# A change to a kernel

A Trainium2 kernel in raw Bass for eight cores. Each change is traced through the code before it is run; then its result is given, and at the end why.

## The inputs

From the reference program:

~~~python
kernel_name = 'mk_seq_preln_d1_jaxref_2048_64ff3f'
~~~

The reference program's inputs, by name, type and shape, before any split over the cores:

~~~text
L0_attn_x: float32 [2, 4096, 2048]
L0_attn_Wqkv: float32 [2048, 6144]
L0_attn_bqkv: float32 [6144]
L0_attn_Wout: float32 [2048, 2048]
L0_attn_bout: float32 [2048]
L0_attn_slopes: float32 [16]
L0_ffn_w_gate: float32 [2048, 8]
L0_ffn_wi_0: float32 [8, 2048, 1024]
L0_ffn_wi_1: float32 [8, 2048, 1024]
L0_ffn_wo: float32 [8, 1024, 2048]
~~~

## The kernel

This version passes the check below. Parts that the changes do not touch are left out, as marked.

~~~python
import contextlib
import numpy as np
import ml_dtypes
import concourse.bass as bass
import concourse.mybir as mybir
from concourse.bass_utils import run_bass_kernel_spmd
F32 = mybir.dt.float32
BF16 = mybir.dt.bfloat16
U32 = mybir.dt.uint32
AF = mybir.ActivationFunctionType
ALU = mybir.AluOpType
P = 128
NT = 8
NPT = 24
NTT = NPT + NT
H = 16
NPAIR = 8
C = 2048
NCH = 16
NE = 8
M = 1024
NHC = 8
KB = 1024
KiB = 1024
NB = 23
NW = 10
NW2 = 4
NCONV = (NE - 1) * NW
BIG = 20000
NCR = 8 + 8 + 64 + 64 + NB + NB + 1 + 1 + 1 + NW
def build_program():
    nc = bass.Bass("TRN2", target_bir_lowering=False)
    stack = contextlib.ExitStack()
    def dram(name, shape, dtype, kind):
        return nc.dram_tensor(name, shape, dtype, kind=kind).ap()
    d_x = dram("xs", [KB, C], F32, "ExternalInput")
    d_xp = dram("xp", [NPT * P, C], F32, "ExternalInput")
    d_wkv = dram("wkv_im", [NPAIR, P, NCH * 512], F32, "ExternalInput")
    d_wq = dram("wq_im", [NPAIR, P, NCH * 256], F32, "ExternalInput")
    d_bkv = dram("bkv_im", [NPAIR, 512], F32, "ExternalInput")
    d_bq = dram("bq_im", [P, H], F32, "ExternalInput")
    d_wout = dram("wout", [C, C], F32, "ExternalInput")
    d_bout = dram("bout", [1, C], F32, "ExternalInput")
    d_slopes = dram("slopes", [1, H], F32, "ExternalInput")
    d_wg = dram("wg_im", [P, NCH * NE], F32, "ExternalInput")
    d_wffn = dram("wffn_im", [NE * NW * P, 2 * C], F32, "ExternalInput")
    d_sq = dram("c_sq", [P, 4 * P], BF16, "ExternalInput")
    d_pts = dram("c_pts", [P, 2 * (NPT + 1)], F32, "ExternalInput")
    d_wo32 = dram("wo32_im", [NE * NW2 * P, C], F32, "ExternalInput")
    d_tri = dram("c_tri2", [P, 2 * P], BF16, "ExternalInput")
    d_rt = dram("c_rt", [P, NCR], F32, "ExternalInput")
    d_zero = dram("c_zero", [P, C], F32, "ExternalInput")
    d_minit = dram("c_minit", [NE * KB + NB * P, 2], F32, "ExternalInput")
    d_y = dram("y", [KB + P, C], F32, "ExternalOutput")
    d_xn = dram("xnd", [KB + P, C], BF16, "Internal")
    d_meta = dram("metad", [NE * KB + NB * P, 2], F32, "Internal")
    d_wb = dram("wbd", [NCONV * P, 2 * C], BF16, "Internal")
    d_aT = dram("aTd", [NPAIR, P, 2 * KB], BF16, "Internal")
    B = 18 * KiB
    def at(name, shape, dtype, off):
        return nc.alloc_sbuf_tensor_at(name, shape, dtype, offset=B + off)
    s_xT = at("s_xT", [P, NTT * C], BF16, 0)
    s_wkv = at("s_wkv", [P, 2 * NCH * 512], BF16, 128 * KiB)
    s_wq = at("s_wq", [P, NCH * 256], BF16, 160 * KiB)
    s_aT = at("s_aT", [P, 2 * KB], BF16, 168 * KiB)
    s_xh0 = at("s_xh0", [P, C], BF16, 172 * KiB)
    s_xh1 = at("s_xh1", [P, C], BF16, 168 * KiB)
    s_xi01 = at("s_xi01", [P, 2 * C], F32, 144 * KiB)
    s_xi2 = at("s_xi2", [P, C], F32, 120 * KiB)
    s_wgf = at("s_wgf", [P, NCH * NE], F32, 160 * KiB)
    o = 176 * KiB
    def nxt(name, shape, dtype):
        nonlocal o
        h = at(name, shape, dtype, o)
        o += (int(np.prod(shape[1:])) * (2 if dtype == BF16 else 4) + 31) // 32 * 32
        return h
    s_qT = nxt("s_qT", [P, 2 * KB], BF16)
# ... lines 78 to 90 left out
    NKV = 6
    o_kv = o
    s_kv = nxt("s_kv", [P, NKV * 512], BF16)
    NKP = 4
# ... lines 95 to 108 left out
    s_xr0 = at("s_xr0", [P, C], F32, 152 * KiB)
    s_xr1 = at("s_xr1", [P, C], F32, 176 * KiB)
    s_xr2 = at("s_xr2", [P, C], F32, 144 * KiB)
    s_bout = at("s_bout", [P, C], F32, 160 * KiB)
    s_xn0 = at("s_xn0", [P, C], BF16, 172 * KiB)
    s_xn1 = at("s_xn1", [P, C], BF16, 92 * KiB)
    s_x2T = at("s_x2T", [P, 2 * C], BF16, o_kv)
    s_tri2 = at("s_tri2", [P, 2 * P], BF16, o_dec)
    s_rt = at("s_rt", [P, NCR], F32, o_bkv)
    r = o_bkv + KiB
    def nxr(name, shape, dtype):
        nonlocal r
        h = at(name, shape, dtype, r)
        r += (int(np.prod(shape[1:])) * (2 if dtype == BF16 else 4) + 31) // 32 * 32
        return h
    s_lgt = nxr("s_lgt", [P, NE], F32)
    s_max8 = nxr("s_max8", [P, NE], F32)
    s_idx8 = nxr("s_idx8", [P, NE], U32)
    s_idxf = nxr("s_idxf", [P, 2], F32)
    s_dx = nxr("s_dx", [P, 1], F32)
    s_den = nxr("s_den", [P, 1], F32)
    s_oh = nxr("s_oh", [P, 2 * NE], F32)
    s_ohs = nxr("s_ohs", [P, NE], BF16)
    s_rk = nxr("s_rk", [P, NE], F32)
    s_ohr = nxr("s_ohr", [P, 2 * NE], F32)
    s_pos = nxr("s_pos", [P, 2 * 2], U32)
    s_posf = nxr("s_posf", [P, 2], F32)
    s_meta = nxr("s_meta", [P, 2 * 4], F32)
    s_carry = nxr("s_carry", [P, NE], F32)
    s_cnt = nxr("s_cnt", [P, NE], F32)
    assert r <= o_bkv + 2 * KiB, r - o_bkv
    s_wo = at("s_wo", [P, 4 * 2 * C], BF16, 0)
    s_xg = at("s_xg", [P, 3 * C], BF16, 32 * KiB)
    s_xgT = at("s_xgT", [P, 2 * C], BF16, 44 * KiB)
    s_silu = at("s_silu", [P, 2 * KB], BF16, 52 * KiB)
    s_inter = at("s_inter", [P, 2 * KB], BF16, 56 * KiB)
    s_inT = at("s_inT", [P, 2 * KB], BF16, 60 * KiB)
    s_yb = at("s_yb", [P, 2 * C], F32, 64 * KiB)
    s_wi = at("s_wi", [P, 8 * 2 * C], BF16, 96 * KiB)
    r = 80 * KiB
    s_t64 = nxr("s_t64", [P, 64], F32)
    s_u64 = nxr("s_u64", [P, 64], F32)
    s_nb = nxr("s_nb", [P, NE], F32)
    s_end = nxr("s_end", [P, NE], F32)
    s_ge = nxr("s_ge", [P, NB * NE], F32)
    s_gn = nxr("s_gn", [P, NB * NE], F32)
    s_eb = nxr("s_eb", [P, NB + 1], F32)
    s_off = nxr("s_off", [P, NB], F32)
    s_row = nxr("s_row", [P, NB], F32)
    s_midx = nxr("s_midx", [P, NB], U32)
    s_chg = nxr("s_chg", [P, NB], F32)
    s_wr = nxr("s_wr", [P, NB], F32)
    s_widx = nxr("s_widx", [P, NB * NW], U32)
    s_wr2 = nxr("s_wr2", [P, NB], F32)
    s_widx2 = nxr("s_widx2", [P, NB * NW2], U32)
    s_mt = nxr("s_mt", [P, NB * 2], F32)
    assert r <= 92 * KiB, r
    q = 0
    def rtcols(n):
        nonlocal q
        q += n
        return s_rt[:, q - n:q]
    c_iota8, c_e1024, c_thr, c_pre = rtcols(8), rtcols(8), rtcols(64), rtcols(64)
    c_b, c_bp, c_p, c_pw, c_pw2, c_w128 = rtcols(NB), rtcols(NB), rtcols(1), rtcols(1), rtcols(1), rtcols(NW)
    def xr(tt):
        return (s_xr0, s_xr1, s_xr2)[tt % 3]
    def xn(tt):
        return s_xn1 if tt % 2 else s_xn0
    def piece(c):
        if c < 8:
            return s_wi[:, c * 2 * C:(c + 1) * 2 * C]
        if c < NW:
            return s_wo[:, (c - 8) * 2 * C:(c - 7) * 2 * C]
        return s_wo[:, (c - 6) * C:(c - 5) * C]
# ... lines 183 to 186 left out
    pbs = [stack.enter_context(nc.psum_tensor(f"pb{i}", [P, 512], F32)) for i in range(8)]
    def pbank(i, n=512):
        return pbs[i].ap()[:, 0:n]
    def pbankb(i, n):
        return pbs[i].ap().bitcast(BF16)[:, 0:n]
    def sem(name):
        return stack.enter_context(nc.semaphore(name))
    def semn(name, n=2):
        return [sem(name + str(i)) for i in range(n)]
    d_const, d_wkvl, d_wql, d_bkvl = sem("d_const"), semn("d_wkvl"), sem("d_wql"), sem("d_bkvl")
    d_xl, d_aTo, d_aTl, d_wo2l = semn("d_xl", 3), sem("d_aTo"), sem("d_aTl"), semn("d_wo2l", 16)
    d_boutl, d_xrl, d_x1o, d_xno = sem("d_boutl"), semn("d_xrl", 3), semn("d_x1o", 3), semn("d_xno")
    d_init, d_initp, d_rtl, d_cv, d_ms = sem("d_init"), sem("d_initp"), sem("d_rtl"), semn("d_cv"), semn("d_ms")
    d_mt, d_xg, d_w, d_sc = semn("d_mt", 4), semn("d_xg", 3), semn("d_w", NW + NW2), sem("d_sc")
    a_neg, a_con, a_dec, a_qrow, a_std, a_ln, a_te = (sem(n) for n in ("a_neg", "a_con", "a_dec", "a_qrow", "a_std", "a_ln", "a_te"))
    a_kp, a_kt, a_o, a_q = sem("a_kp"), sem("a_kt"), sem("a_o"), sem("a_q")
    a_dx, a_xt, a_sl, a_y = sem("a_dx"), sem("a_xt"), sem("a_sl"), sem("a_y")
    v_own, v_set, v_rs, v_dec = sem("v_own"), sem("v_set"), sem("v_rs"), sem("v_dec")
    v_agg, v_nmr, v_te, v_kv, v_s, v_sbf = (sem(n) for n in ("v_agg", "v_nmr", "v_te", "v_kv", "v_s", "v_sbf"))
    v_scm, v_qd, v_res, v_mx, v_oh, v_pos = (sem(n) for n in ("v_scm", "v_qd", "v_res", "v_mx", "v_oh", "v_pos"))
    v_midx, v_widx, v_xt, v_in, v_it, v_y = (sem(n) for n in ("v_midx", "v_widx", "v_xt", "v_in", "v_it", "v_y"))
    p_tp, p_kv, p_su, p_q, p_kt, p_sc, p_o = (sem(n) for n in ("p_tp", "p_kv", "p_su", "p_q", "p_kt", "p_sc", "p_o"))
    p_op, p_g, p_rk = sem("p_op"), sem("p_g"), sem("p_rk")
    p_xt, p_f1, p_it, p_f2 = sem("p_xt"), sem("p_f1"), sem("p_it"), sem("p_f2")
    g_xb = sem("g_xb")
    def xbuf(n):
        return n % 3 if n <= 26 else (n - 27) % 2
    def xprev(n):
        before = [m for m in range(n) if xbuf(m) == xbuf(n)]
        return before[-1] if before else None
    def xuse(n):
        return len([m for m in range(n + 1) if xbuf(m) == xbuf(n)])
    def xtile(n):
        b = xbuf(n)
        return s_xi2[:, :] if b == 2 else s_xi01[:, b * C:(b + 1) * C]
    def xhat(n):
        return s_xh1 if n % 2 else s_xh0
    def tbank(n):
        if n >= 28:
            return 7, 2
        return (4, 5) if n % 2 else (6, 7)
    def units(p):
        if p == 0:
            seq = []
            for t in range(NTT):
                seq.append(("kv", t))
                if t == 25:
                    seq += [("q", 0), ("q", 1)]
                if t == 29:
                    seq += [("q", 2), ("q", 3)]
            return seq
        return [("q", g) for g in range(4)] + [("kv", t) for t in range(NTT)]
    def slots_after(p, unit):
        kind, i = unit
        if kind == "kv":
            return [(p, i - NPT)] if i >= NPT else []
        return [(p - 1, 8 + i)] if p >= 1 else []
    QBANK = (7, 2, 7, 2)
    def kvstep(p, t):
        return NTT * p + t
    def su(p, t):
        return 31 * p + t
    def kvsl(s, a, b):
        base = (s % NKV) * 512
        return s_kv[:, base + a:base + b]
    def kpsl(m, hh):
        base = (m % NKP) * 256 + hh * P
        return s_kp[:, base:base + P]
    def in_slot(j, lag):
        c = j - lag
        return c if 0 <= c < NT else None
    OPBANK = ((0, 1), (3, 7))
    def sync_program(sp):
        def load_x(n):
            if xprev(n) is not None:
                sp.wait_ge(a_ln, xprev(n) + 1)
            src = d_xp[n * P:(n + 1) * P, :] if n < NPT else d_x[(n - NPT) * P:(n - NPT + 1) * P, :]
            sp.dma_start(out=xtile(n), in_=src).then_inc(d_xl[xbuf(n)], 16)
# ... lines 265 to 269 left out
        for n in range(1, NTT):
            load_x(n)
        sp.dma_start(out=d_y[KB:KB + P, :], in_=d_zero).then_inc(d_init, 16)
        sp.dma_start(out=d_meta, in_=d_minit).then_inc(d_init, 16)
        for p in range(1, NPAIR):
            sp.wait_ge(v_kv, NTT * p)
# ... lines 276 to 284 left out
        def load_xr(tt):
            sp.dma_start(out=xr(tt)[:, :], in_=d_x[tt * P:(tt + 1) * P, :]).then_inc(d_xrl[tt % 3], 16)
# ... lines 287 to 295 left out
        for tt in range(NT):
# ... lines 297 to 300 left out
            sp.wait_ge(v_res, 2 * (tt + 1))
            sp.dma_start(out=d_y[rows, :], in_=xr(tt)[:, :]).then_inc(d_x1o[tt % 3], 16)
            sp.wait_ge(a_ln, NTT + tt + 1)
            sp.dma_start(out=d_xn[rows, :], in_=xn(tt)[:, :]).then_inc(d_xno[tt % 2], 16)
    def pool_program(po):
        def load_wkv(p):
            if p == 1:
                po.wait_ge(a_ln, NTT)
            elif p >= 2:
                po.wait_ge(p_kv, NTT * (p - 1))
            for hf in range(2):
                dst = s_wkv[:, (p % 2) * 8192 + hf * 4096:(p % 2) * 8192 + (hf + 1) * 4096]
                po.dma_start(out=dst, in_=d_wkv[p, :, hf * 4096:(hf + 1) * 4096]).then_inc(d_wkvl[hf], 16)
        def load_wq(p):
            if p == 0:
                po.wait_ge(v_set, 2)
            else:
                po.wait_ge(p_q, 4 * p)
            po.dma_start(out=s_wq[:], in_=d_wq[p]).then_inc(d_wql, 16)
        def convert(i):
            if i >= 2:
                po.wait_ge(d_cv[i % 2], 16 * (i // 2))
            po.dma_start(out=d_wb[i * P:(i + 1) * P, :], in_=d_wffn[(NW + i) * P:(NW + i + 1) * P, :]).then_inc(d_cv[i % 2], 16)
        load_wkv(0)
        load_wq(0)
        po.dma_start(out=d_xn[KB:KB + P, :], in_=d_zero).then_inc(d_initp, 16)
        for i in range(6):
            po.wait_ge(a_ln, 8 + 4 * i)
# ... lines 329 to 338 left out
            po.wait_ge(p_kv, kvstep(NPAIR - 1, h) + 1)
            po.dma_start(out=s_wo2[:, h * C:(h + 1) * C], in_=d_wout[h * P:(h + 1) * P, :]).then_inc(d_wo2l[h], 16)
        po.wait_ge(p_kv, NTT * NPAIR)
        def load_first(c):
            src = d_wffn[c * P:(c + 1) * P, :] if c < NW else d_wo32[(c - NW) * P:(c - NW + 1) * P, :]
            po.dma_start(out=piece(c), in_=src).then_inc(d_w[c], 16)
        def scatter_meta(tt):
            par = tt % 2
            po.wait_ge(v_pos, tt + 1)
            for k in range(2):
                po.indirect_dma_start(
                    d_meta, bass.IndirectOffsetOnAxis(ap=s_pos[:, 2 * par + k:2 * par + k + 1], axis=0),
                    s_meta[:, 4 * par + 2 * k:4 * par + 2 * k + 2], None).then_inc(d_ms[par], 16)
        def add_bout(tt):
            po.wait_ge(d_xrl[tt % 3], 16 * (tt // 3 + 1))
            po.tensor_tensor(xr(tt)[:, :], xr(tt)[:, :], s_bout[:], ALU.add).then_inc(g_xb, 1)
        for c in range(6):
            load_first(c)
        po.wait_ge(d_boutl, 16)
        po.wait_ge(d_init, 32)
        po.wait_ge(d_initp, 16)
        for tt in range(NT):
            add_bout(tt)
            if tt >= 3:
                scatter_meta(tt - 3)
        po.wait_ge(d_x1o[2], 32)
        po.wait_ge(a_ln, NTT + 6)
        load_first(6)
        scatter_meta(NT - 3)
        po.wait_ge(d_x1o[0], 48)
        po.wait_ge(a_ln, NTT + 7)
        load_first(7)
        scatter_meta(NT - 2)
        scatter_meta(NT - 1)
        def gather_meta(b):
            po.indirect_dma_start(s_mt[:, 2 * b:2 * b + 2], None, d_meta,
                                  bass.IndirectOffsetOnAxis(ap=s_midx[:, b:b + 1], axis=0)).then_inc(d_mt[b % 4], 16)
        def tokens(b):
            return bass.IndirectOffsetOnAxis(ap=s_mt[:].bitcast(U32)[:, 2 * b:2 * b + 1], axis=0)
        def gather_x(b):
            po.wait_ge(d_mt[b % 4], 16 * (b // 4 + 1))
            if b >= 3:
                po.wait_ge(p_xt, 2 * (b - 2))
            po.indirect_dma_start(s_xg[:, (b % 3) * C:(b % 3 + 1) * C], None, d_xn, tokens(b)).then_inc(d_xg[b % 3], 16)
        def gather_w2(b, i):
            po.indirect_dma_start(piece(NW + i), None, d_wo32,
                                  bass.IndirectOffsetOnAxis(ap=s_widx2[:, b * NW2 + i:b * NW2 + i + 1], axis=0),
                                  bounds_check=last_row2, oob_is_err=False).then_inc(d_w[NW + i], 16)
        def gather_w(b, c):
            po.indirect_dma_start(piece(c), None, d_wb,
                                  bass.IndirectOffsetOnAxis(ap=s_widx[:, b * NW + c:b * NW + c + 1], axis=0),
                                  bounds_check=last_row, oob_is_err=False).then_inc(d_w[c], 16)
        def scatter_y(b):
            po.wait_ge(a_y, 2 * (b + 1))
            po.wait_ge(v_y, 2 * (b + 1))
            if b >= 1:
                po.wait_ge(d_sc, 16 * b)
            po.indirect_dma_start(d_y, tokens(b), s_yb[:, (b % 2) * C:(b % 2 + 1) * C], None,
                                  compute_op=ALU.add).then_inc(d_sc, 16)
        po.wait_ge(v_midx, 1)
        po.wait_ge(d_ms[0], 16 * NT)
        po.wait_ge(d_ms[1], 16 * NT)
        for b in range(4):
            gather_meta(b)
        po.wait_ge(d_xno[0], 64)
        po.wait_ge(d_xno[1], 64)
        gather_x(0)
        gather_x(1)
        po.wait_ge(p_op, 2 * NT)
        for c in range(8, NW + NW2):
            load_first(c)
        last_row = po.to_reg(NCONV * P - 1)
        last_row2 = po.to_reg(NE * NW2 * P - 1)
        po.wait_ge(v_widx, 2)
        for par in range(2):
# ... lines 414 to 417 left out
        for b in range(NB):
# ... lines 419 to 421 left out
                gather_meta(b + 4)
            if b + 1 < NB:
                for c in range(8):
                    po.wait_ge(p_f1, 8 * b + c + 1)
                    gather_w(b + 1, c)
            if b >= 1:
                for c in range(8, NW):
                    po.wait_ge(p_f2, 8 * (b - 1) + 2 * (c - 7))
                    gather_w(b, c)
                for i in range(NW2):
                    po.wait_ge(p_f2, 8 * (b - 1) + 5 + i)
                    gather_w2(b, i)
                scatter_y(b - 1)
        scatter_y(NB - 1)
        po.wait_ge(d_sc, 16 * NB)
    def scalar_program(act):
        act.wait_ge(v_set, 3)
        for t in range(NPT + 1):
            act.activation(s_rs[:, t * H:(t + 1) * H], s_negs[:], AF.Exp, scale=s_pts[:, t:t + 1]).then_inc(a_con, 1)
        act.activation(s_dcoef[:], s_negs[:], AF.Exp, scale=float(P)).then_inc(a_con, 1)
        def exp_qrow(p):
            for hh in range(2):
                act.activation(s_qrow[:, hh * P:(hh + 1) * P], c_iota, AF.Exp,
                               scale=s_negs[:, 2 * p + hh:2 * p + hh + 1]).then_inc(a_qrow, 1)
        def exp_decay(p):
            if p >= 1:
                act.wait_ge(v_scm, NT * p)
            for hh in range(2):
                act.activation(s_dec[:, hh * P:(hh + 1) * P], c_diff, AF.Exp,
                               scale=s_negs[:, 2 * p + hh:2 * p + hh + 1]).then_inc(a_dec, 1)
        exp_qrow(0)
        exp_decay(0)
        def std(n, par):
            act.wait_ge(v_agg, n + 1)
            act.activation(s_rstd[:, par:par + 1], s_aggr[:, 2 * par + 1:2 * par + 2], AF.Sqrt, bias=s_eps[:]).then_inc(a_std, 1)
        def apply(n, src, dst, par):
            act.wait_ge(v_nmr, n + 1)
            if n >= 2:
                act.wait_ge(p_tp, 2 * (n - 1))
            act.activation(dst, src, AF.Identity, bias=s_nmr[:, par:par + 1], scale=s_rstd[:, par:par + 1]).then_inc(a_ln, 1)
        def evict_t(n):
            act.wait_ge(p_tp, 2 * n + 1)
            act.copy(s_xT[:, n * C:n * C + KB], pbankb(tbank(n)[0], KB)).then_inc(a_te, 1)
        def first_norm(n):
            apply(n, xtile(n), xhat(n)[:, :], n % 2)
        def kprime(p, t):
            s, m = kvstep(p, t), su(p, t)
            act.wait_ge(v_kv, s + 1)
            if p == 0 and t == 0:
                act.wait_ge(v_rs, 1)
            if m >= NKP:
                act.wait_ge(p_su, m - NKP + 1)
            col = min(t, NPT) * H + 2 * p
            act.activation(kpsl(m, 0), kvsl(s, 0, P), AF.Identity, scale=s_rs[:, col:col + 1])
            act.activation(kpsl(m, 1), kvsl(s, P, 2 * P), AF.Identity, scale=s_rs[:, col + 1:col + 2]).then_inc(a_kp, 1)
        def slot(p, j):
            c = in_slot(j, 2)
# ... lines 479 to 485 left out
            if c is not None:
# ... lines 487 to 492 left out
                dst = s_aT[:].rearrange("p (h t) -> p h t", h=2)[:, :, c * P:(c + 1) * P]
                act.copy(dst, pbank(6, 256).rearrange("p (h t) -> p h t", h=2)).then_inc(a_o, 1)
        def evict_q(p, g):
            q = 4 * p + g
            half, hh = g // 2, g % 2
            act.wait_ge(p_q, q + 1)
            if p >= 1:
                act.wait_ge(p_sc, NT * (p - 1) + 4 * (half + 1))
            dst = s_qT[:, hh * KB + half * 512:hh * KB + (half + 1) * 512]
            act.activation(dst, pbank(QBANK[g]), AF.Identity, bias=s_bq[:, 2 * p + hh:2 * p + hh + 1]).then_inc(a_q, 1)
        std(0, 0)
        first_norm(0)
# ... lines 505 to 537 left out
        def evict_t2(tt):
            n = NTT + tt
            act.wait_ge(p_tp, 2 * n + 1)
            act.copy(s_x2T[:, (tt % 2) * C:(tt % 2) * C + KB], pbankb(4, KB)).then_inc(a_te, 1)
        def gate_exp(tt):
            act.wait_ge(v_mx, tt + 1)
            act.activation(s_dx[:], s_max8[:, 0:1], AF.Exp, bias=s_max8[:, 1:2], scale=-1.0).then_inc(a_dx, 1)
        for tt in range(NT):
            n, par = NTT + tt, tt % 2
# ... lines 547 to 555 left out
        gate_exp(NT - 1)
        def evict_x(b):
            act.wait_ge(p_xt, 2 * b + 1)
            act.copy(s_xgT[:, (b % 2) * C:(b % 2) * C + KB], pbankb(6, KB)).then_inc(a_xt, 1)
        def silu(b):
            par = b % 2
            act.wait_ge(p_f1, 8 * (b + 1))
            if b >= 2:
                act.wait_ge(v_in, 2 * (b - 1))
            for i in range(2):
                act.activation(s_silu[:, par * KB + i * 512:par * KB + (i + 1) * 512], pbank(i), AF.Silu).then_inc(a_sl, 1)
        def evict_y(b, half):
            par = b % 2
            act.wait_ge(p_f2, 8 * b + 4 * half + 4)
            if half == 0 and b >= 2:
                act.wait_ge(d_sc, 16 * (b - 1))
            y0 = par * C + half * KB
            act.activation(s_yb[:, y0:y0 + 512], pbank(4), AF.Copy, scale=s_mt[:, 2 * b + 1:2 * b + 2]).then_inc(a_y, 1)
        evict_x(0)
        for b in range(NB):
            silu(b)
            if b >= 1:
                evict_y(b - 1, 0)
            if b + 1 < NB:
                evict_x(b + 1)
            if b >= 1:
                evict_y(b - 1, 1)
        evict_y(NB - 1, 0)
        evict_y(NB - 1, 1)
    def vector_program(ve):
        own = 0
        def then_own(inst):
            nonlocal own
            own += 1
            inst.then_inc(v_own, 1)
        ve.memset(s_eps[:], 1e-5).then_inc(v_set, 1)
        ve.wait_ge(d_const, 5 * 16)
        ve.tensor_copy(s_wg[:], s_wgf[:]).then_inc(v_set, 1)
        ve.tensor_scalar(s_negs[:], s_slo[:], -1.0, None, ALU.mult).then_inc(v_set, 1)
        def stats(n, xsl, par):
            stt = s_stat[:, par * 24:par * 24 + 24]
            for q in range(4):
                then_own(ve.bn_stats(stt[:, 6 * q:6 * q + 6], xsl[:, 512 * q:512 * (q + 1)]))
            ve.wait_ge(v_own, own)
            if n >= 2:
                ve.wait_ge(a_ln, n - 1)
            ve.bn_aggr(s_aggr[:, par * 2:par * 2 + 2], stt).then_inc(v_agg, 1)
        def scales(n, par):
            rst = s_rstd[:, par:par + 1]
            ve.wait_ge(a_std, n + 1)
            then_own(ve.reciprocal(rst, rst))
            ve.wait_ge(v_own, own)
            ve.tensor_scalar(s_nmr[:, par:par + 1], s_aggr[:, 2 * par:2 * par + 1], rst, -1.0, ALU.mult, ALU.mult).then_inc(v_nmr, 1)
        def first_stats(n):
            ve.wait_ge(d_xl[xbuf(n)], 16 * xuse(n))
            stats(n, xtile(n), n % 2)
        def evict_t(n):
            ve.wait_ge(p_tp, 2 * n + 2)
            ve.tensor_copy(s_xT[:, n * C + KB:(n + 1) * C], pbankb(tbank(n)[1], KB)).then_inc(v_te, 1)
        def evict_kv(p, t):
# ... lines 616 to 620 left out
            if u >= 0:
# ... lines 622 to 624 left out
                else:
                    ve.wait_ge(p_o, NT * up + ut - NPT + 1)
            ve.tensor_tensor(kvsl(s, 0, 512), pbank(s % 2), s_bkv[:], ALU.add).then_inc(v_kv, 1)
        def mask_decay(p):
            ve.wait_ge(a_dec, 2 * (p + 1))
            ve.tensor_tensor(s_dec[:].rearrange("p (h t) -> p h t", h=2), s_dec[:].rearrange("p (h t) -> p h t", h=2),
                             c_tri.unsqueeze(1).broadcast_to([P, 2, P]), ALU.mult).then_inc(v_dec, 1)
        def first_state(p):
            k = NT * p
            ve.wait_ge(p_su, su(p, NPT))
            if p >= 1:
                ve.wait_ge(v_sbf, k)
                ve.wait_ge(p_o, k - 3)
            ve.tensor_copy(s_S[:], pbank(2, 256)).then_inc(v_s, 1)
            ve.tensor_copy(s_Sbf[:, (k % 4) * 256:(k % 4 + 1) * 256], pbank(2, 256)).then_inc(v_sbf, 1)
        def slot(p, j):
            c = in_slot(j, 2)
# ... lines 642 to 657 left out
            if c is not None:
# ... lines 659 to 662 left out
                if k >= 2:
                    ve.wait_ge(p_o, k - 1)
                ve.tensor_tensor(s_scm[:, (k % 2) * 256:(k % 2 + 1) * 256], pbank(5, 256), s_dec[:], ALU.mult).then_inc(v_scm, 1)
        def evict_q(p, g):
            q = 4 * p + g
            half, hh = g // 2, g % 2
            ve.wait_ge(a_q, q + 1)
            if g == 0:
                ve.wait_ge(a_qrow, 2 * (p + 1))
            if p >= 1:
                ve.wait_ge(p_o, NT * (p - 1) + 4 * (half + 1))
            dst = s_qdT[:, hh * KB + half * 512:hh * KB + (half + 1) * 512]
            row = s_qrow[:, hh * P:(hh + 1) * P].unsqueeze(1).broadcast_to([P, 4, P])
            ve.scalar_tensor_tensor(dst.rearrange("p (c t) -> p c t", c=4), pbank(QBANK[g]).rearrange("p (c t) -> p c t", c=4),
                                    s_bq[:, 2 * p + hh:2 * p + hh + 1], row, ALU.add, ALU.mult).then_inc(v_qd, 1)
        first_stats(0)
        scales(0, 0)
# ... lines 680 to 689 left out
        mask = s_pts[:, NPT + 1:].unsqueeze(2).broadcast_to([P, NPT + 1, H])
        ve.tensor_tensor(rs3, rs3, mask, ALU.mult).then_inc(v_rs, 1)
        mask_decay(0)
        for p in range(NPAIR):
# ... lines 694 to 719 left out
        def residual(tt, half):
            ve.wait_ge(p_op, 2 * tt + half + 1)
            if half == 0:
                ve.wait_ge(g_xb, tt + 1)
            for b in range(2):
                cs = slice(half * KB + b * 512, half * KB + (b + 1) * 512)
                res = ve.tensor_tensor(xr(tt)[:, cs], pbank(OPBANK[half][b]), xr(tt)[:, cs], ALU.add)
            res.then_inc(v_res, 1)
        def evict_t2(tt):
            n = NTT + tt
            ve.wait_ge(p_tp, 2 * n + 2)
            ve.tensor_copy(s_x2T[:, (tt % 2) * C + KB:(tt % 2 + 1) * C], pbankb(5, KB)).then_inc(v_te, 1)
        def chain(inst):
            then_own(inst)
            ve.wait_ge(v_own, own)
        oh3 = s_oh[:].rearrange("p (k e) -> p k e", k=2)
        ohr3 = s_ohr[:].rearrange("p (k e) -> p k e", k=2)
        def top2(tt):
            par = tt % 2
            ve.wait_ge(p_g, tt + 1)
            chain(ve.tensor_copy(s_lgt[:], pbank(6, NE)))
            if tt >= 1:
                ve.wait_ge(a_dx, tt)
            ve.max(s_max8[:], s_lgt[:]).then_inc(v_mx, 1)
            ve.wait_ge(v_mx, tt + 1)
            chain(ve.max_index(s_idx8[:], s_max8[:], s_lgt[:]))
            chain(ve.tensor_copy(s_idxf[:], s_idx8[:, 0:2]))
            if tt == 0:
                ve.wait_ge(d_rtl, 32)
                then_own(ve.tensor_copy(s_carry[:], c_e1024))
            for k in range(2):
                then_own(ve.tensor_scalar(oh3[:, k, :], c_iota8, s_idxf[:, k:k + 1], None, ALU.is_equal))
            ve.wait_ge(v_own, own)
            ve.tensor_tensor(s_ohs[:], oh3[:, 0, :], oh3[:, 1, :], ALU.add).then_inc(v_oh, 1)
            ve.wait_ge(a_dx, tt + 1)
            chain(ve.tensor_scalar(s_den[:], s_dx[:], 1.0, None, ALU.add))
            if tt >= 2:
                ve.wait_ge(d_ms[par], 32 * (tt // 2))
            w1, w2 = s_meta[:, 4 * par + 1:4 * par + 2], s_meta[:, 4 * par + 3:4 * par + 4]
            chain(ve.reciprocal(w1, s_den[:]))
            then_own(ve.tensor_mul(w2, s_dx[:], w1))
            for k in range(2):
                tok = s_meta[:].bitcast(U32)[:, 4 * par + 2 * k:4 * par + 2 * k + 1]
                then_own(ve.tensor_scalar(tok, c_p, float(tt * P), None, ALU.add))
            ve.wait_ge(p_rk, tt + 1)
            chain(ve.tensor_tensor(s_rk[:], pbank(2)[:, 0:NE], s_carry[:], ALU.add))
            then_own(ve.tensor_tensor(s_carry[:], pbank(2)[:, NE:2 * NE], s_carry[:], ALU.add))
            chain(ve.tensor_tensor(ohr3, oh3, s_rk[:].unsqueeze(1).broadcast_to([P, 2, NE]), ALU.mult))
            chain(ve.tensor_reduce(s_posf[:], ohr3, mybir.AxisListType.X, ALU.add))
            ve.tensor_copy(s_pos[:, 2 * par:2 * par + 2], s_posf[:]).then_inc(v_pos, 1)
        for tt in range(NT):
            n, par = NTT + tt, tt % 2
            residual(tt, 0)
            if tt >= 2:
                top2(tt - 2)
            residual(tt, 1)
# ... lines 776 to 787 left out
        AX = mybir.AxisListType.X
# ... lines 789 to 799 left out
        chain(ve.tensor_tensor(gn3, ge3, s_nb[:].unsqueeze(1).broadcast_to([P, NB, NE]), ALU.mult))
        chain(ve.tensor_reduce(s_off[:], gn3, AX, ALU.add))
        chain(ve.scalar_tensor_tensor(s_row[:], s_eb[:, 1:NB + 1], float(KB), c_bp, ALU.mult, ALU.add))
        ve.scalar_tensor_tensor(s_midx[:], s_off[:], -float(P), s_row[:], ALU.mult, ALU.add).then_inc(v_midx, 1)
        then_own(ve.tensor_tensor(s_chg[:], s_eb[:, 1:NB + 1], s_eb[:, 0:NB], ALU.is_gt))
        chain(ve.tensor_scalar(s_wr[:], s_eb[:, 1:NB + 1], float(NW * P), c_pw, ALU.mult, ALU.add))
        chain(ve.scalar_tensor_tensor(s_wr[:], s_chg[:], -float(BIG), s_wr[:], ALU.mult, ALU.add))
        ve.tensor_tensor(s_widx[:].rearrange("p (b c) -> p b c", c=NW), s_wr[:].unsqueeze(2).broadcast_to([P, NB, NW]),
                         c_w128.unsqueeze(1).broadcast_to([P, NB, NW]), ALU.add).then_inc(v_widx, 1)
        chain(ve.tensor_scalar(s_wr2[:], s_eb[:, 1:NB + 1], float(NW2 * P), c_pw2, ALU.mult, ALU.add))
        chain(ve.scalar_tensor_tensor(s_wr2[:], s_chg[:], -float(BIG), s_wr2[:], ALU.mult, ALU.add))
        ve.tensor_tensor(s_widx2[:].rearrange("p (b c) -> p b c", c=NW2), s_wr2[:].unsqueeze(2).broadcast_to([P, NB, NW2]),
                         c_w128[:, 0:NW2].unsqueeze(1).broadcast_to([P, NB, NW2]), ALU.add).then_inc(v_widx, 1)
        def evict_x(b):
            ve.wait_ge(p_xt, 2 * b + 2)
            ve.tensor_copy(s_xgT[:, (b % 2) * C + KB:(b % 2 + 1) * C], pbankb(7, KB)).then_inc(v_xt, 1)
        def product(b):
            par = b % 2
            for i in range(2):
                sl = slice(par * KB + i * 512, par * KB + (i + 1) * 512)
                ve.wait_ge(a_sl, 2 * b + i + 1)
                ve.tensor_tensor(s_inter[:, sl], s_silu[:, sl], pbank(2 + i), ALU.mult).then_inc(v_in, 1)
        def evict_i(b):
            ve.wait_ge(p_it, b + 1)
            ve.tensor_copy(s_inT[:, (b % 2) * KB:(b % 2 + 1) * KB], pbankb(0, KB)).then_inc(v_it, 1)
        def evict_y(b, half):
            par = b % 2
            ve.wait_ge(p_f2, 8 * b + 4 * half + 4)
            if half == 0:
                ve.wait_ge(d_mt[b % 4], 16 * (b // 4 + 1))
                if b >= 2:
                    ve.wait_ge(d_sc, 16 * (b - 1))
            y0 = par * C + half * KB + 512
            ve.tensor_scalar(s_yb[:, y0:y0 + 512], pbank(5), s_mt[:, 2 * b + 1:2 * b + 2], None, ALU.mult).then_inc(v_y, 1)
        evict_x(0)
        for b in range(NB):
            product(b)
            if b >= 1:
                evict_y(b - 1, 0)
            if b + 1 < NB:
                evict_x(b + 1)
            evict_i(b)
            if b >= 1:
                evict_y(b - 1, 1)
        evict_y(NB - 1, 0)
        evict_y(NB - 1, 1)
    def tensor_program(te):
        te.wait_ge(d_const, 5 * 16)
        def transposes(n, banks, src):
            te.wait_ge(a_ln, n + 1)
            for i in range(2):
                for q in range(8):
                    ch = 8 * i + q
                    tp = te.transpose(pbankb(banks[i], KB)[:, q * P:(q + 1) * P], src[:, ch * P:(ch + 1) * P], c_ident)
                tp.then_inc(p_tp, 1)
        def first_transposes(n):
            if n >= 28:
                te.wait_ge(v_qd, 2)
            prev = n - 1 if n >= 29 else n - 2
            if prev >= 0:
                te.wait_ge(a_te, prev + 1)
                te.wait_ge(v_te, prev + 1)
            transposes(n, tbank(n), xhat(n))
# ... lines 863 to 876 left out
        def state(p, t):
            s, m = kvstep(p, t), su(p, t)
            te.wait_ge(a_kp, m + 1)
            if t == 0 and p >= 1:
                te.wait_ge(v_sbf, NT * (p - 1) + 1)
                te.wait_ge(v_qd, 4 * p + 4)
            for hh in range(2):
                mm = te.matmul(pbank(2)[:, hh * P:(hh + 1) * P], kpsl(m, hh), kvsl(s, 256 + hh * P, 256 + (hh + 1) * P),
                               start=(t == 0 and hh == 0), stop=(t == NPT - 1), skip_group_check=True)
            mm.then_inc(p_su, 1)
        def slot(p, j):
            c = in_slot(j, 2)
            if c is not None:
# ... lines 890 to 899 left out
                if c < NT - 1:
                    m = su(p, NPT + c)
                    te.wait_ge(a_kp, m + 1)
                    te.wait_ge(v_s, k + 1 if c else k)
                    for hh in range(2):
                        mm = te.matmul(pbank(3)[:, hh * P:(hh + 1) * P], kpsl(m, hh), kvsl(s, 256 + hh * P, 256 + (hh + 1) * P),
# ... lines 906 to 974 left out
        def transposes2(tt):
            n = NTT + tt
            te.wait_ge(a_te, n)
            te.wait_ge(v_te, n)
            transposes(n, (4, 5), xn(tt))
        def gate(tt):
            n = NTT + tt
            te.wait_ge(a_te, n + 1)
            te.wait_ge(v_te, n + 1)
            if tt >= 1:
                te.wait_ge(v_oh, tt)
            for ch in range(NCH):
                mm = te.matmul(pbank(6, NE), s_x2T[:, (tt % 2) * C + ch * P:(tt % 2) * C + (ch + 1) * P],
                               s_wg[:, ch * NE:(ch + 1) * NE], start=(ch == 0), stop=(ch == NCH - 1))
            mm.then_inc(p_g, 1)
        def rank(tt):
            if tt == 0:
                te.wait_ge(d_rtl, 32)
            te.wait_ge(v_oh, tt + 1)
            if tt >= 1:
                te.wait_ge(v_pos, tt)
            te.matmul(pbank(2)[:, 0:NE], s_tri2[:, 0:P], s_ohs[:], start=True, stop=True, skip_group_check=True)
            te.matmul(pbank(2)[:, NE:2 * NE], s_tri2[:, P:2 * P], s_ohs[:], start=False, stop=True,
                      skip_group_check=True).then_inc(p_rk, 1)
# ... lines 999 to 1023 left out
        for tt in range(NT):
# ... lines 1025 to 1041 left out
        def transposes_x(b):
            te.wait_ge(d_xg[b % 3], 16 * (b // 3 + 1))
            if b >= 1:
                te.wait_ge(a_xt, b)
                te.wait_ge(v_xt, b)
            for i in range(2):
                for q in range(8):
                    ch = 8 * i + q
                    tp = te.transpose(pbankb(6 + i, KB)[:, q * P:(q + 1) * P],
                                      s_xg[:, (b % 3) * C + ch * P:(b % 3) * C + (ch + 1) * P], c_ident)
                tp.then_inc(p_xt, 1)
        def transposes_i(b):
            te.wait_ge(v_in, 2 * (b + 1))
            for hc in range(NHC):
                tp = te.transpose(pbankb(0, KB)[:, hc * P:(hc + 1) * P],
                                  s_inter[:, (b % 2) * KB + hc * P:(b % 2) * KB + (hc + 1) * P], c_ident)
            tp.then_inc(p_it, 1)
        def ffn1(b):
# ... lines 1060 to 1064 left out
            for ch in range(NCH):
                c = ch // 2
                if ch % 2 == 0:
                    te.wait_ge(d_w[c], 16 * (b + 1))
                lhs = s_xgT[:, (b % 2) * C + ch * P:(b % 2) * C + (ch + 1) * P]
                for i in range(4):
# ... lines 1071 to 1074 left out
        def ffn2(b, half):
            te.wait_ge(v_it, b + 1)
            if 2 * b + half >= 1:
                te.wait_ge(a_y, 2 * b + half)
                te.wait_ge(v_y, 2 * b + half)
            for hc in range(NHC):
                c = 8 + hc // 4 if half == 0 else NW + hc // 2
                if hc % (2 if half else 4) == 0:
                    te.wait_ge(d_w[c], 16 * (b + 1))
                lhs = s_inT[:, (b % 2) * KB + hc * P:(b % 2) * KB + (hc + 1) * P]
                for i in range(2):
# ... lines 1086 to 1108 left out
_PROG_CACHE = {}
def _get_program():
    if "prog" not in _PROG_CACHE:
        _PROG_CACHE["prog"] = build_program()
    return _PROG_CACHE["prog"]
def make_in_maps(L0_attn_x, L0_attn_Wqkv, L0_attn_bqkv, L0_attn_Wout, L0_attn_bout,
# ... lines 1115 to 1135 left out
    diff = (jj[None, :] - jj[:, None]) * tri
    sq = np.concatenate([np.eye(P, dtype=f32), diff, tri, np.broadcast_to(jj[None, :], (P, P))], axis=1)
    sq = np.ascontiguousarray(sq.astype(ml_dtypes.bfloat16))
    tri2 = np.concatenate([(jj[:, None] < jj[None, :]).astype(f32), np.ones((P, P), f32)], axis=1)
    tri2 = np.ascontiguousarray(tri2.astype(ml_dtypes.bfloat16))
    w1 = np.concatenate([wi0, wi1], axis=2).reshape(NE, 8, 2, P, C).transpose(0, 1, 3, 2, 4).reshape(NE, 8, P, 2 * C)
    w2 = wo[:, :, 0:KB].reshape(NE, 2, 4, P, KB).transpose(0, 1, 3, 2, 4).reshape(NE, 2, P, 2 * C)
    wo32_im = np.ascontiguousarray(wo[:, :, KB:].reshape(NE, 4, 2, P, KB).transpose(0, 1, 3, 2, 4).reshape(NE * NW2 * P, C))
    wffn_im = np.ascontiguousarray(np.concatenate([w1, w2], axis=1).reshape(NE * NW * P, 2 * C))
    e8 = np.arange(NE, dtype=f32)
    thr = np.broadcast_to(P * e8[None, :], (NE, NE)).copy()
    thr[0, 0] = -1.0
    pre = (e8[None, :] <= e8[:, None]).astype(f32)
    row = np.concatenate([e8, KB * e8, thr.reshape(-1), pre.reshape(-1), np.arange(NB, dtype=f32)])
    rt = np.concatenate([np.broadcast_to(row[None, :], (P, row.size)),
                         P * np.arange(NB, dtype=f32)[None, :] + jj[:, None],
                         jj[:, None], jj[:, None] - NW * P + BIG, jj[:, None] + BIG,
                         np.broadcast_to(P * np.arange(NW, dtype=f32)[None, :], (P, NW))], axis=1)
    rt = np.ascontiguousarray(rt.astype(f32))
    zero = np.zeros((P, C), f32)
    minit = np.zeros((NE * KB + NB * P, 2), f32)
    minit[:, 0] = (KB + np.arange(NE * KB + NB * P) % P).astype(np.uint32).view(f32)
    in_maps = []
    for r in range(8):
        b, s = r // 4, r % 4
        xp = np.zeros((NPT * P, C), f32)
        if s > 0:
            xp[NPT * P - s * KB:] = x[b, 0:s].reshape(s * KB, C)
        pts = np.zeros((P, 2 * (NPT + 1)), f32)
        for pt in range(NPT - s * 8, NPT):
            pts[:, pt] = (P - jj) + P * (NPT - 1 - pt)
            pts[:, NPT + 1 + pt] = 1.0
        pts[:, NPT] = P - jj
        pts[:, 2 * NPT + 1] = 1.0
        in_maps.append({
# ... lines 1171 to 1174 left out
            "slopes": slopes, "wg_im": wg_im, "wffn_im": wffn_im,
            "c_sq": sq, "c_pts": pts, "wo32_im": wo32_im, "c_tri2": tri2, "c_rt": rt, "c_zero": zero, "c_minit": minit,
        })
    return in_maps
def kernel(L0_attn_x, L0_attn_Wqkv, L0_attn_bqkv, L0_attn_Wout, L0_attn_bout,
           L0_attn_slopes, L0_ffn_w_gate, L0_ffn_wi_0, L0_ffn_wi_1, L0_ffn_wo):
    nc = _get_program()
    in_maps = make_in_maps(L0_attn_x, L0_attn_Wqkv, L0_attn_bqkv, L0_attn_Wout, L0_attn_bout,
                           L0_attn_slopes, L0_ffn_w_gate, L0_ffn_wi_0, L0_ffn_wi_1, L0_ffn_wo)
    res = run_bass_kernel_spmd(nc, in_maps, core_ids=list(range(8)))
    shards = [res.results[r]["y"][:KB] for r in range(8)]
    out = np.stack(shards, axis=0).reshape(2, 4 * KB, C).astype(np.float32)
    return out
~~~

## The check

Each version is built for the chip and then run in the instruction-level simulator with its race detector on. The run must end, and the outputs must be finite and agree with the reference within bounds. A version can fail by a data race, a semaphore race, a deadlock, NaN or inf, wrong values, a read of memory that it has not written, or a refusal by the build. The simulator fills memory that was never written with NaN and refuses most reads of bytes that still belong to an earlier tile.

## Change 1, to the kernel above

~~~diff
--- before.py
+++ after.py
@@ -27,6 +27,8 @@
 NW2 = 4
 NCONV = (NE - 1) * NW
 BIG = 20000
+NMT = 4
+NYB = 3
 NCR = 8 + 8 + 64 + 64 + NB + NB + 1 + 1 + 1 + NW
 def build_program():
     nc = bass.Bass("TRN2", target_bir_lowering=False)
@@ -50,10 +52,10 @@
     d_tri = dram("c_tri2", [P, 2 * P], BF16, "ExternalInput")
     d_rt = dram("c_rt", [P, NCR], F32, "ExternalInput")
     d_zero = dram("c_zero", [P, C], F32, "ExternalInput")
-    d_minit = dram("c_minit", [NE * KB + NB * P, 2], F32, "ExternalInput")
+    d_minit = dram("c_minit", [NE * KB + NB * P, NMT], F32, "ExternalInput")
     d_y = dram("y", [KB + P, C], F32, "ExternalOutput")
     d_xn = dram("xnd", [KB + P, C], BF16, "Internal")
-    d_meta = dram("metad", [NE * KB + NB * P, 2], F32, "Internal")
+    d_meta = dram("metad", [NE * KB + NB * P, NMT], F32, "Internal")
     d_wb = dram("wbd", [NCONV * P, 2 * C], BF16, "Internal")
     d_aT = dram("aTd", [NPAIR, P, 2 * KB], BF16, "Internal")
     B = 18 * KiB
@@ -133,7 +135,9 @@
     s_ohr = nxr("s_ohr", [P, 2 * NE], F32)
     s_pos = nxr("s_pos", [P, 2 * 2], U32)
     s_posf = nxr("s_posf", [P, 2], F32)
-    s_meta = nxr("s_meta", [P, 2 * 4], F32)
+    s_meta = nxr("s_meta", [P, 2 * 2 * NMT], F32)
+    s_sec = nxr("s_sec", [P, 1], F32)
+    s_tok = nxr("s_tok", [P, 2], F32)
     s_carry = nxr("s_carry", [P, NE], F32)
     s_cnt = nxr("s_cnt", [P, NE], F32)
     assert r <= o_bkv + 2 * KiB, r - o_bkv
@@ -143,7 +147,7 @@
     s_silu = at("s_silu", [P, 2 * KB], BF16, 52 * KiB)
     s_inter = at("s_inter", [P, 2 * KB], BF16, 56 * KiB)
     s_inT = at("s_inT", [P, 2 * KB], BF16, 60 * KiB)
-    s_yb = at("s_yb", [P, 2 * C], F32, 64 * KiB)
+    s_yb = at("s_yb", [P, NYB * C], F32, 160 * KiB)
     s_wi = at("s_wi", [P, 8 * 2 * C], BF16, 96 * KiB)
     r = 80 * KiB
     s_t64 = nxr("s_t64", [P, 64], F32)
@@ -161,7 +165,7 @@
     s_widx = nxr("s_widx", [P, NB * NW], U32)
     s_wr2 = nxr("s_wr2", [P, NB], F32)
     s_widx2 = nxr("s_widx2", [P, NB * NW2], U32)
-    s_mt = nxr("s_mt", [P, NB * 2], F32)
+    s_mt = nxr("s_mt", [P, NB * NMT], F32)
     assert r <= 92 * KiB, r
     q = 0
     def rtcols(n):
@@ -197,7 +201,7 @@
     d_xl, d_aTo, d_aTl, d_wo2l = semn("d_xl", 3), sem("d_aTo"), sem("d_aTl"), semn("d_wo2l", 16)
     d_boutl, d_xrl, d_x1o, d_xno = sem("d_boutl"), semn("d_xrl", 3), semn("d_x1o", 3), semn("d_xno")
     d_init, d_initp, d_rtl, d_cv, d_ms = sem("d_init"), sem("d_initp"), sem("d_rtl"), semn("d_cv"), semn("d_ms")
-    d_mt, d_xg, d_w, d_sc = semn("d_mt", 4), semn("d_xg", 3), semn("d_w", NW + NW2), sem("d_sc")
+    d_mt, d_xg, d_w, d_sc = semn("d_mt", 4), semn("d_xg", 3), semn("d_w", NW + NW2), [semn("d_s" + k, NYB) for k in "ab"]
     a_neg, a_con, a_dec, a_qrow, a_std, a_ln, a_te = (sem(n) for n in ("a_neg", "a_con", "a_dec", "a_qrow", "a_std", "a_ln", "a_te"))
     a_kp, a_kt, a_o, a_q = sem("a_kp"), sem("a_kt"), sem("a_o"), sem("a_q")
     a_dx, a_xt, a_sl, a_y = sem("a_dx"), sem("a_xt"), sem("a_sl"), sem("a_y")
@@ -348,7 +352,7 @@
             for k in range(2):
                 po.indirect_dma_start(
                     d_meta, bass.IndirectOffsetOnAxis(ap=s_pos[:, 2 * par + k:2 * par + k + 1], axis=0),
-                    s_meta[:, 4 * par + 2 * k:4 * par + 2 * k + 2], None).then_inc(d_ms[par], 16)
+                    s_meta[:, NMT * (2 * par + k):NMT * (2 * par + k + 1)], None).then_inc(d_ms[par], 16)
         def add_bout(tt):
             po.wait_ge(d_xrl[tt % 3], 16 * (tt // 3 + 1))
             po.tensor_tensor(xr(tt)[:, :], xr(tt)[:, :], s_bout[:], ALU.add).then_inc(g_xb, 1)
@@ -371,15 +375,16 @@
         scatter_meta(NT - 2)
         scatter_meta(NT - 1)
         def gather_meta(b):
-            po.indirect_dma_start(s_mt[:, 2 * b:2 * b + 2], None, d_meta,
+            po.indirect_dma_start(s_mt[:, NMT * b:NMT * (b + 1)], None, d_meta,
                                   bass.IndirectOffsetOnAxis(ap=s_midx[:, b:b + 1], axis=0)).then_inc(d_mt[b % 4], 16)
-        def tokens(b):
-            return bass.IndirectOffsetOnAxis(ap=s_mt[:].bitcast(U32)[:, 2 * b:2 * b + 1], axis=0)
+        def tokens(b, col=0):
+            return bass.IndirectOffsetOnAxis(ap=s_mt[:].bitcast(U32)[:, NMT * b + col:NMT * b + col + 1], axis=0)
         def gather_x(b):
             po.wait_ge(d_mt[b % 4], 16 * (b // 4 + 1))
             if b >= 3:
                 po.wait_ge(p_xt, 2 * (b - 2))
-            po.indirect_dma_start(s_xg[:, (b % 3) * C:(b % 3 + 1) * C], None, d_xn, tokens(b)).then_inc(d_xg[b % 3], 16)
+            po.indirect_dma_start(s_xg[:, (b % 3) * C:(b % 3 + 1) * C], None, d_xn, tokens(b),
+                                  bounds_check=last_tok if b >= 3 else last_x, oob_is_err=False).then_inc(d_xg[b % 3], 16)
         def gather_w2(b, i):
             po.indirect_dma_start(piece(NW + i), None, d_wo32,
                                   bass.IndirectOffsetOnAxis(ap=s_widx2[:, b * NW2 + i:b * NW2 + i + 1], axis=0),
@@ -388,13 +393,16 @@
             po.indirect_dma_start(piece(c), None, d_wb,
                                   bass.IndirectOffsetOnAxis(ap=s_widx[:, b * NW + c:b * NW + c + 1], axis=0),
                                   bounds_check=last_row, oob_is_err=False).then_inc(d_w[c], 16)
-        def scatter_y(b):
-            po.wait_ge(a_y, 2 * (b + 1))
-            po.wait_ge(v_y, 2 * (b + 1))
-            if b >= 1:
-                po.wait_ge(d_sc, 16 * b)
-            po.indirect_dma_start(d_y, tokens(b), s_yb[:, (b % 2) * C:(b % 2 + 1) * C], None,
-                                  compute_op=ALU.add).then_inc(d_sc, 16)
+        def scatter_y(b, second):
+            if second:
+                if b >= 1:
+                    po.wait_ge(d_sc[0][(b - 1) % NYB], 16 * ((b - 1) // NYB + 1))
+            else:
+                po.wait_ge(a_y, 2 * (b + 1))
+                po.wait_ge(v_y, 2 * (b + 1))
+            po.indirect_dma_start(d_y, tokens(b, 2 + second), s_yb[:, (b % NYB) * C:(b % NYB + 1) * C], None,
+                                  compute_op=ALU.add, bounds_check=last_tok, oob_is_err=False).then_inc(d_sc[second][b % NYB], 16)
+        last_tok, last_x = po.to_reg(KB - 1), po.to_reg(KB + P - 1)
         po.wait_ge(v_midx, 1)
         po.wait_ge(d_ms[0], 16 * NT)
         po.wait_ge(d_ms[1], 16 * NT)
@@ -431,9 +439,13 @@
                 for i in range(NW2):
                     po.wait_ge(p_f2, 8 * (b - 1) + 5 + i)
                     gather_w2(b, i)
-                scatter_y(b - 1)
-        scatter_y(NB - 1)
-        po.wait_ge(d_sc, 16 * NB)
+                scatter_y(b - 1, 0)
+                scatter_y(b - 1, 1)
+        scatter_y(NB - 1, 0)
+        scatter_y(NB - 1, 1)
+        for b in range(NB - NYB, NB):
+            po.wait_ge(d_sc[0][b % NYB], 16 * (b // NYB + 1))
+            po.wait_ge(d_sc[1][b % NYB], 16 * (b // NYB + 1))
     def scalar_program(act):
         act.wait_ge(v_set, 3)
         for t in range(NPT + 1):
@@ -565,12 +577,12 @@
             for i in range(2):
                 act.activation(s_silu[:, par * KB + i * 512:par * KB + (i + 1) * 512], pbank(i), AF.Silu).then_inc(a_sl, 1)
         def evict_y(b, half):
-            par = b % 2
             act.wait_ge(p_f2, 8 * b + 4 * half + 4)
-            if half == 0 and b >= 2:
-                act.wait_ge(d_sc, 16 * (b - 1))
-            y0 = par * C + half * KB
-            act.activation(s_yb[:, y0:y0 + 512], pbank(4), AF.Copy, scale=s_mt[:, 2 * b + 1:2 * b + 2]).then_inc(a_y, 1)
+            if half == 0 and b >= NYB:
+                act.wait_ge(d_sc[0][b % NYB], 16 * (b // NYB))
+                act.wait_ge(d_sc[1][b % NYB], 16 * (b // NYB))
+            y0 = (b % NYB) * C + half * KB
+            act.activation(s_yb[:, y0:y0 + 512], pbank(4), AF.Copy, scale=s_mt[:, NMT * b + 1:NMT * b + 2]).then_inc(a_y, 1)
         evict_x(0)
         for b in range(NB):
             silu(b)
@@ -747,6 +759,7 @@
             if tt == 0:
                 ve.wait_ge(d_rtl, 32)
                 then_own(ve.tensor_copy(s_carry[:], c_e1024))
+            then_own(ve.tensor_scalar(s_sec[:], s_idxf[:, 0:1], s_idxf[:, 1:2], float(BIG), ALU.is_gt, ALU.mult))
             for k in range(2):
                 then_own(ve.tensor_scalar(oh3[:, k, :], c_iota8, s_idxf[:, k:k + 1], None, ALU.is_equal))
             ve.wait_ge(v_own, own)
@@ -755,12 +768,19 @@
             chain(ve.tensor_scalar(s_den[:], s_dx[:], 1.0, None, ALU.add))
             if tt >= 2:
                 ve.wait_ge(d_ms[par], 32 * (tt // 2))
-            w1, w2 = s_meta[:, 4 * par + 1:4 * par + 2], s_meta[:, 4 * par + 3:4 * par + 4]
+            m0 = 2 * NMT * par
+            w1, w2 = s_meta[:, m0 + 1:m0 + 2], s_meta[:, m0 + NMT + 1:m0 + NMT + 2]
             chain(ve.reciprocal(w1, s_den[:]))
             then_own(ve.tensor_mul(w2, s_dx[:], w1))
+            mu = s_meta[:].bitcast(U32)
+            chain(ve.tensor_scalar(s_tok[:, 0:1], c_p, s_sec[:], float(tt * P), ALU.add, ALU.add))
+            then_own(ve.tensor_scalar(s_tok[:, 1:2], c_p, s_sec[:], float(BIG + tt * P), ALU.subtract, ALU.add))
             for k in range(2):
-                tok = s_meta[:].bitcast(U32)[:, 4 * par + 2 * k:4 * par + 2 * k + 1]
-                then_own(ve.tensor_scalar(tok, c_p, float(tt * P), None, ALU.add))
+                then_own(ve.tensor_scalar(mu[:, m0 + NMT * k:m0 + NMT * k + 1], c_p, float(tt * P), None, ALU.add))
+            ve.wait_ge(v_own, own)
+            then_own(ve.tensor_copy(mu[:, m0 + 2:m0 + 4], s_tok[:]))
+            for k in range(2):
+                then_own(ve.tensor_copy(mu[:, m0 + NMT + 2 + k:m0 + NMT + 3 + k], s_tok[:, 1 - k:2 - k]))
             ve.wait_ge(p_rk, tt + 1)
             chain(ve.tensor_tensor(s_rk[:], pbank(2)[:, 0:NE], s_carry[:], ALU.add))
             then_own(ve.tensor_tensor(s_carry[:], pbank(2)[:, NE:2 * NE], s_carry[:], ALU.add))
@@ -823,14 +843,14 @@
             ve.wait_ge(p_it, b + 1)
             ve.tensor_copy(s_inT[:, (b % 2) * KB:(b % 2 + 1) * KB], pbankb(0, KB)).then_inc(v_it, 1)
         def evict_y(b, half):
-            par = b % 2
             ve.wait_ge(p_f2, 8 * b + 4 * half + 4)
             if half == 0:
                 ve.wait_ge(d_mt[b % 4], 16 * (b // 4 + 1))
-                if b >= 2:
-                    ve.wait_ge(d_sc, 16 * (b - 1))
-            y0 = par * C + half * KB + 512
-            ve.tensor_scalar(s_yb[:, y0:y0 + 512], pbank(5), s_mt[:, 2 * b + 1:2 * b + 2], None, ALU.mult).then_inc(v_y, 1)
+                if b >= NYB:
+                    ve.wait_ge(d_sc[0][b % NYB], 16 * (b // NYB))
+                    ve.wait_ge(d_sc[1][b % NYB], 16 * (b // NYB))
+            y0 = (b % NYB) * C + half * KB + 512
+            ve.tensor_scalar(s_yb[:, y0:y0 + 512], pbank(5), s_mt[:, NMT * b + 1:NMT * b + 2], None, ALU.mult).then_inc(v_y, 1)
         evict_x(0)
         for b in range(NB):
             product(b)
@@ -1153,7 +1173,8 @@
                          np.broadcast_to(P * np.arange(NW, dtype=f32)[None, :], (P, NW))], axis=1)
     rt = np.ascontiguousarray(rt.astype(f32))
     zero = np.zeros((P, C), f32)
-    minit = np.zeros((NE * KB + NB * P, 2), f32)
+    minit = np.zeros((NE * KB + NB * P, NMT), f32)
+    minit[:, 2:] = np.array([BIG], np.uint32).view(f32)
     minit[:, 0] = (KB + np.arange(NE * KB + NB * P) % P).astype(np.uint32).view(f32)
     in_maps = []
     for r in range(8):
~~~

### Trace

1. The hunks, in order.
 - Constants `NMT = 4` and `NYB = 3` are added.
 - `c_minit` and `metad` widen to 4 columns.
 - `s_meta` grows to 16 columns; `s_sec` and `s_tok` are new.
 - `s_yb` becomes three slots and moves from 64 KiB to 160 KiB.
 - `s_mt` has 4 columns per block.
 - `d_sc` becomes two lists of three semaphores.
 - Pool: meta scatter and gather use width 4, `tokens` takes a column, `gather_x` gets a bound, and each block's `scatter_y` runs in two passes with per-slot semaphores.
 - Scalar and Vector `evict_y`: slot `b % 3`, new waits, new scale column.
 - `top2`: computes `s_sec` and `s_tok` and writes metadata columns 2 and 3.
 - Host: `minit[:, 2:]` holds the bits of 20000.

2. Space. From `o_bkv + KiB`: six 32-byte tiles give 192, `s_oh` 256, `s_ohs` 288, `s_rk` 320, `s_ohr` 384, `s_pos` 416, `s_posf` 448, `s_meta` 512, `s_sec` 544, `s_tok` 576, `s_carry` 608, `s_cnt` 640. The limit is 1024. `s_rt` needs 203 * 4 = 812 bytes and stays below the start of that range. `s_mt` takes 368 bytes in a 12 KiB region whose total is under 5 KiB. The printed semaphores come to about 121 of 256 on the core, of which some are reserved, and the names `d_sa0` to `d_sb2` are new.

3. Does the new `s_yb` overlay something live? Three slots of 8 KiB cover 160 to 184 KiB. `s_wi` is 96 + 64 = up to 160 KiB exactly, so the two touch without overlap. Slot 0 is `s_bout` (160–168). Slot 1 is `s_aT` (168–172) and `s_xn0` (172–176). Slot 2 is `s_xr1` (176–184). Some allocations are left out (lines 78 to 90 and 95 to 108).

4. Slot 0 is first written by `evict_y(0, 0)` after `p_f2 >= 4`. The last reader of `s_bout` is `add_bout(7)` on Pool. It increments `g_xb`, which `residual` awaits before `v_res`; the norm and `d_xn` store follow before block 0's gather. That closes slot 0.

5. Slot 1 is written at b = 1. The last DMA reads of `s_xn0` are the stores for tt = 0, 2, 4, 6, making `d_xno[0]` 64. Pool runs `po.wait_ge(d_xno[0], 64)` before `gather_x(0)`, and the FFN waits on `d_xg` through `transposes_x`. TensorE's reads of `s_aT` and `s_xn0` precede its FFN work; the Trainium skill states that matmuls start and complete in program order.

6. Slot 2 is written at b = 2. The last DMA read of `s_xr1` is the store of tt = 7 on `d_x1o[1]`, which reaches 48. The printed `d_x1o` waits name only `[2]` and `[0]`. Is there a gap? Lines 414 to 417 are left out, so no wait there is assumed. The row store to `d_y` must also precede `scatter_y(0, 0)`, which accumulates into those rows; this diff changes none of the waits ahead of it. Block 2's `d_w[8]` is gathered in Pool trip b = 2, after `scatter_y(0, 0)` of trip 1. Whatever orders that scatter after tt = 7 therefore also orders the slot 2 write. The original kernel's correctness already requires that ordering, so no new obligation arises.

7. `top2` hazards. `s_sec` reads `s_idxf`, which a `chain` has made visible. `s_sec` is tracked by `then_own`, and `ve.wait_ge(v_own, own)` after the one-hots covers it before `s_tok` reads it. Both `s_tok` writes are covered by the added wait before the three copies. Those copies are covered by `chain(s_rk)` before `v_pos`. The `s_meta` overwrite at tt >= 2 still follows `d_ms[par] >= 32 * (tt // 2)`. `c_p` follows the `d_rtl` wait of tt = 0. Operands are legal: one pointer scalar plus an immediate, in SBUF, with fp32 values below 2^24 converted to U32.

8. Indices. With parity 1, `m0 = 8`; weights sit at 9 and 13, tokens at 8 and 12, and pass columns at 10, 11, 14, 15. The scatter takes 8:12 and 12:16, which matches. If the first expert's index is smaller, `s_sec` = 0, `s_tok` = (tok, 20000 + tok); k = 0 gets columns (tok, oob) and k = 1 gets (oob, tok). If larger, `s_sec` = 20000 and the pairs swap. Each token is therefore first-pass in its lower expert and second-pass in its higher one. Padding holds 20000 in both columns; the bound 1023 skips it.

9. Are accumulating scatters unordered on the same row? Blocks run in expert order. First passes of different blocks name disjoint tokens, and so do second passes. Only the second pass of b against first passes of earlier blocks matters. `scatter_y(b, 1)` waits for first pass b - 1; Pool had already waited for b - 2 in `scatter_y(b - 1, 1)`, and so on back. At b = 5: `d_sc[0][1] >= 32` is block 4, and block 3 was awaited by the second pass of 4. This meets the Trainium skill's rule that an accumulating DMA must wait for an earlier access of the same bytes. Within one block tokens are unique. The existing pair of `scatter_meta` DMAs is likewise mutually unordered on distinct rows of one tensor.

10. Slot reuse and semaphores. `evict_y(3, 0)` waits for both lists' element 0 to reach 16, so block 0's two scatters have finished reading. At b = 13 it waits for 64 on element 1: blocks 1, 4, 7, 10. Block b + 3's scatter needs its eviction, so one DMA per semaphore is in flight. At the end b = 20 wants 112 (seven uses of slot 2), while b = 21 and 22 want 128 (eight each). Vector carries the same waits.

11. Progress. Scatters of block 0 are issued in Pool trip b = 1, behind the waits of that trip's gathers, and their own waits need only block 0's evictions; block 3's eviction comes later. No cycle appears.

12. `gather_x` with bound 1023 leaves pad rows of `s_xg` untouched from b = 3. Slots 0 to 2 were filled fully at b = 0, 1, 2 under `last_x` = 1151, including the zero rows. Stale rows are finite, are scaled by weight 0, and their scatter is skipped. `last_tok` and `last_x` are assigned before `gather_x(0)` is called.

13. The riskiest change is dropping full serialisation of accumulations into `d_y`. The chain of first-pass waits in `scatter_y(b, 1)` closes it, together with disjoint tokens per pass. The overlay of `s_xr1` is next, closed by Pool's order. The forecast is a pass, with doubt left for the hidden allocations.

Verdict before the run: it passes the check (chance of passing: 84 in 100).

### Result

The version passed the check. It also gave the right result on a Trainium2 chip.

## Why change 1 passed

A near version failed with a semaphore race:

~~~text
SemaphoreRace: Pool (I-718) waits for semaphore $163 d_sc0 >= 16, which can be met by Pool (I-680) (incremented it to 16) and also by Pool (I-717) (incremented it to 32): on hardware the wait may pass after either.
~~~

From that version to this one:

~~~diff
--- before.py
+++ after.py
@@ -202,5 +202,5 @@
     d_boutl, d_xrl, d_x1o, d_xno = sem("d_boutl"), semn("d_xrl", 3), semn("d_x1o", 3), semn("d_xno")
     d_init, d_initp, d_rtl, d_cv, d_ms = sem("d_init"), sem("d_initp"), sem("d_rtl"), semn("d_cv"), semn("d_ms")
-    d_mt, d_xg, d_w, d_sc = semn("d_mt", 4), semn("d_xg", 3), semn("d_w", NW + NW2), semn("d_sc")
+    d_mt, d_xg, d_w, d_sc = semn("d_mt", 4), semn("d_xg", 3), semn("d_w", NW + NW2), [semn("d_s" + k, NYB) for k in "ab"]
     a_neg, a_con, a_dec, a_qrow, a_std, a_ln, a_te = (sem(n) for n in ("a_neg", "a_con", "a_dec", "a_qrow", "a_std", "a_ln", "a_te"))
     a_kp, a_kt, a_o, a_q = sem("a_kp"), sem("a_kt"), sem("a_o"), sem("a_q")
@@ -397,10 +397,10 @@
             if second:
                 if b >= 1:
-                    po.wait_ge(d_sc[0], 16 * b)
+                    po.wait_ge(d_sc[0][(b - 1) % NYB], 16 * ((b - 1) // NYB + 1))
             else:
                 po.wait_ge(a_y, 2 * (b + 1))
                 po.wait_ge(v_y, 2 * (b + 1))
             po.indirect_dma_start(d_y, tokens(b, 2 + second), s_yb[:, (b % NYB) * C:(b % NYB + 1) * C], None,
-                                  compute_op=ALU.add, bounds_check=last_tok, oob_is_err=False).then_inc(d_sc[second], 16)
+                                  compute_op=ALU.add, bounds_check=last_tok, oob_is_err=False).then_inc(d_sc[second][b % NYB], 16)
         last_tok, last_x = po.to_reg(KB - 1), po.to_reg(KB + P - 1)
         po.wait_ge(v_midx, 1)
@@ -444,6 +444,7 @@
         scatter_y(NB - 1, 0)
         scatter_y(NB - 1, 1)
-        po.wait_ge(d_sc[0], 16 * NB)
-        po.wait_ge(d_sc[1], 16 * NB)
+        for b in range(NB - NYB, NB):
+            po.wait_ge(d_sc[0][b % NYB], 16 * (b // NYB + 1))
+            po.wait_ge(d_sc[1][b % NYB], 16 * (b // NYB + 1))
     def scalar_program(act):
         act.wait_ge(v_set, 3)
@@ -579,6 +580,6 @@
             act.wait_ge(p_f2, 8 * b + 4 * half + 4)
             if half == 0 and b >= NYB:
-                act.wait_ge(d_sc[0], 16 * (b - NYB + 1))
-                act.wait_ge(d_sc[1], 16 * (b - NYB + 1))
+                act.wait_ge(d_sc[0][b % NYB], 16 * (b // NYB))
+                act.wait_ge(d_sc[1][b % NYB], 16 * (b // NYB))
             y0 = (b % NYB) * C + half * KB
             act.activation(s_yb[:, y0:y0 + 512], pbank(4), AF.Copy, scale=s_mt[:, NMT * b + 1:NMT * b + 2]).then_inc(a_y, 1)
@@ -847,6 +848,6 @@
                 ve.wait_ge(d_mt[b % 4], 16 * (b // 4 + 1))
                 if b >= NYB:
-                    ve.wait_ge(d_sc[0], 16 * (b - NYB + 1))
-                    ve.wait_ge(d_sc[1], 16 * (b - NYB + 1))
+                    ve.wait_ge(d_sc[0][b % NYB], 16 * (b // NYB))
+                    ve.wait_ge(d_sc[1][b % NYB], 16 * (b // NYB))
             y0 = (b % NYB) * C + half * KB + 512
             ve.tensor_scalar(s_yb[:, y0:y0 + 512], pbank(5), s_mt[:, NMT * b + 1:NMT * b + 2], None, ALU.mult).then_inc(v_y, 1)
~~~

The easiest place to break was the semaphore behind the new scatters. Change 1 drops the old `po.wait_ge(d_sc, 16 * b)`, which let one accumulating DMA run at a time, so first-pass scatters of neighbouring blocks can now be in flight together.

In the near version they shared `d_sc[0]`. The wait `po.wait_ge(d_sc[0], 16 * b)` with b = 1 asks for 16. Block 0's first pass raises it to 16, and block 1's first pass, already issued, raises it to 32. The message names this: I-718 waits for 16, met by I-680 or by I-717: the increments that take `d_sc[0]` to 16 and to 32 are those two scatters. The DMA page of the Trainium skill gives the mechanism: two DMAs in flight on one semaphore can fill each other's count.

Here `.then_inc(d_sc[second][b % NYB], 16)` gives each pass of each slot its own semaphore. The next increment of one element is block b + 3's, which follows `a_y` and `v_y`, and those follow `evict_y(b + 3, 0)`'s wait for `16 * (b // NYB)` of the new b. One increment per semaphore is open at a time.

Rows of `d_y` stay ordered: `(b - 1) % NYB` makes each second pass wait for the first pass before it, and tokens within one pass are distinct.

The trace in hindsight. The forecast was right. Steps 9 and 10 decided it: the order of first and second passes, and "one DMA per semaphore is in flight".

Step 2: "The printed semaphores come to about 121"; recounted from the printed declarations after the change they come to 121. Step 10: "b = 20 wants 112 (seven uses of slot 2)"; 20 // 3 + 1 = 7 is right, and "b = 21 and 22 want 128 (eight each)" is right too. Step 3 is incomplete: it omits the printed tiles `s_wq`, `s_wgf`, `s_xh0`, `s_xh1` and `s_qT`, whose bytes were already reused, before the change, by the tiles it lists.

Steps 3 and 6 rested on left-out lines; step 6 inferred the `s_xr1` order from the passing kernel's own needs. The pass settles, for the simulator, the doubts over hidden allocations and that order; the chip run gave the right result.

To carry over. When a change lets several DMAs that used one counting semaphore overlap, check for each wait whether a later DMA already in flight can supply the count, and whether each in-flight slot has its own semaphore.
